# A change to a kernel

A Trainium2 kernel in raw Bass. Each change is traced through the code before it is run; then its result is given, and at the end why.

## The inputs

The reference program's inputs, by name, type and shape:

~~~text
x: float32 [4, 1024, 512]
ctx_1024: float32 [4, 1024, 512]
L0_attn_w_qkv: float32 [1536, 512]
L0_attn_b_qkv: float32 [1536]
L0_attn_w_out: float32 [512, 512]
L0_attn_b_out: float32 [512]
L0_xattn_W_out: float32 [512, 512]
L0_xattn_b_out: float32 [512]
L0_ffn_Wg: float32 [512, 8]
L0_ffn_A: float32 [8, 512, 16]
L0_ffn_B: float32 [8, 16, 512]
L1_attn_Wq: float32 [512, 512]
L1_attn_bq: float32 [512]
L1_attn_Wk: float32 [512, 512]
L1_attn_bk: float32 [512]
L1_attn_Wv: float32 [512, 512]
L1_attn_bv: float32 [512]
L1_xattn_wq: float32 [1024, 512]
L1_xattn_wk: float32 [1024, 512]
L1_xattn_wv: float32 [1024, 512]
L1_xattn_wo: float32 [512, 1024]
L1_ffn_weight: float8_e4m3fn [512, 512]
L1_ffn_weight_scale: float32 []
L1_ffn_bias: float32 [512]
~~~

## The kernel

This version passes the check below. Parts that the changes do not touch are left out, as marked.

~~~python
from contextlib import ExitStack
import concourse.bass as bass
from concourse import mybir
F32 = mybir.dt.float32
F16 = mybir.dt.float16
BF16 = mybir.dt.bfloat16
U8 = mybir.dt.uint8
U16 = mybir.dt.uint16
U32 = mybir.dt.uint32
F8 = mybir.dt.float8e4
ALU = mybir.AluOpType
ACT = mybir.ActivationFunctionType
X_AXIS = mybir.AxisListType.X
B = 4
S = 1024
D = 512
P = 128
NT = S // P
# ... lines 19 to 25 left out
def tokens_in(ap, b, t):
    return ap[bass.ds(b * S + t * P, P), :]
# ... lines 28 to 47 left out
        self.turn, self.x_turn = 0, 0
# ... lines 49 to 73 left out
        self.stored, self.turn = consts.stored, consts.turn * B
# ... lines 75 to 79 left out
class Norm(Residual):
    def __init__(self, nc, sb, sem, tag, consts, psum, width=S, first=0, slots=NT):
# ... lines 82 to 184 left out
def tokens_flip(pe, k, b, t, bank):
# ... lines 186 to 190 left out
    for c in range(2 * KC):
        p, at = divmod(c, KC)
        last = pe.transpose(k.n.psum[:, bank, :].bitcast(F16)[:, c * P:(c + 1) * P],
                            k.halves[:, slot, p, at * P:(at + 1) * P], k.n.consts.ident_h[:, :])
# ... lines 195 to 202 left out
def tokens_keep(sp, k, b, t, by_tensor=False):
# ... lines 204 to 273 left out
def stream_rows(sp, n, x_in, x_out, k, before=None, beside=None, by_tensor=False):
# ... lines 275 to 364 left out
def square_jobs(pair, dram, cols=D):
# ... lines 366 to 404 left out
GR = P // DH
# ... lines 406 to 408 left out
class LocalHeads:
# ... lines 410 to 431 left out
    def unit(self, u):
        tile, at = divmod(u, self.per_tile)
        return tile, (at // 2) * self.chunks, at % 2
# ... lines 435 to 503 left out
    def weigh(self, pe, b, u, ahead):
# ... lines 505 to 509 left out
        for g in range(self.chunks):
            for j in range(2):
                head, at = GR * (g0 + g) + 2 * s + j, g * 2 + j
                if self.blocks == 2:
                    parts = [(i, at, tile - 1 + i) for i in range(self.first_key(u) // P, 2)]
                else:
                    parts = [(at // 4, at % 4, tile)]
                terms = [(*part, p, q) for part in parts for p, q in TERMS]
                for n, (i, slot, block, p, q) in enumerate(terms):
                    last = pe.matmul(self.psum[:, WEIGH_BANK, at * VC:(at + 1) * VC],
# ... lines 520 to 522 left out
    def tensor(self, pe, b, ahead, before_tile=None):
# ... lines 524 to 527 left out
        for step in range(self.units + 2):
            if step + 2 < self.units:
                pe.wait_ge(self.exped, self.heads * (self.units * b + step + 1))
                tile, at = divmod(step + 2, self.per_tile)
                if at == 0 and before_tile is not None:
# ... lines 533 to 603 left out
NW = -(-S // QW)
PADDED = QW * (NW - 1) + P
SQ = PADDED
def window_attention(nc, consts, psum, x_in, x_out, dram):
    stack, sb, sem = scoped(nc)
    with stack:
# ... lines 610 to 640 left out
        real_cols = slice(HALF_WIN, HALF_WIN + S)
        def item_bank(i):
            return (i + 4) % 8
        def item(i):
            if i < QK_ITEMS:
                m, half = (i % (2 * KC)) // 2, i % 2
                first = half * 512 + (HALF_WIN if i >= QK_ITEMS // 2 else 0)
# ... lines 648 to 652 left out
        with nc.Block() as block:
# ... lines 654 to 664 left out
            def _(pool):
                for part in range(2):
                    for edge in (slice(0, HALF_WIN), slice(HALF_WIN + S, PADDED)):
                        pool.memset(n.xt[part][:, :, edge], 0.0).then_inc(pads_ready, 1)
                for part in range(2):
                    for edge in (slice(0, HALF_WIN), slice(HALF_WIN + S, PADDED)):
                        pool.memset(kt[part][:, :, edge], 0.0)
                    pool.memset(qt[part][:, :, S:SQ], 0.0)
# ... lines 673 to 694 left out
            def _(pe):
                pe.wait_ge(pads_ready, 4)
                def project(b, i):
# ... lines 698 to 704 left out
                    if i < QK_ITEMS:
                        m, half = (i % (2 * KC)) // 2, i % 2
                        wt = wq if i < QK_ITEMS // 2 else wk
                        cols = slice(HALF_WIN + half * 512, HALF_WIN + half * 512 + 512)
# ... lines 709 to 774 left out
def block_attention(nc, consts, psum, x_in, x_out, dram):
    stack, sb, sem = scoped(nc)
    with stack:
# ... lines 778 to 784 left out
        kt_stage, v_stage = sb("ba_kt_stage", [P, KC, S], F32), sb("ba_v_stage", [P, NT, D], F32)
# ... lines 786 to 791 left out
        def load_context(sp, b, tiles, loaded):
            cols = slice(tiles[0] * P, (tiles[-1] + 1) * P)
            sp.dma_start(kt_stage[:, :, cols], dram["ctx_t"][b * D:(b + 1) * D, cols]
                         .rearrange("(k p) s -> p k s", p=P)).then_inc(loaded, 16)
            sp.dma_start(v_stage[:, tiles[0]:tiles[-1] + 1, :], dram["ctx"][b * S + tiles[0] * P:b * S + (tiles[-1] + 1) * P, :]
                         .rearrange("(t p) d -> p t d", p=P)).then_inc(loaded, 16)
        mask = sb("ba_mask", [P, 4 * P], BF16)
        kt = [sb(f"ba_kt{p}", [P, KC, S], F16) for p in range(2)]
        v = [sb(f"ba_v{p}", [P, NT, H, VC], F16) for p in range(2)]
        ot = [sb(f"ba_ot{p}", [P, KC, S], F16) for p in range(2)]
# ... lines 802 to 821 left out
        with nc.Block() as block:
            @block.sync
            def _(sp):
                def keep_context(b):
                    sp.wait_ge(ctx_lo, PIECES * NT * (b + 1))
                    for p in range(2):
                        sp.dma_start(dram["ctx_parts"][p][b * P:(b + 1) * P, :],
                                     kt[p][:, :, :].rearrange("p k s -> p (k s)")).then_inc(kept, 16)
                def before(b, follows):
                    keep_context(b)
                    if follows:
                        load_context(sp, b + 1, range(NT), ctx_loaded)
# ... lines 834 to 837 left out
                load_context(sp, 0, range(EARLY), ctx_begun)
                for t in range(1, EARLY):
                    a.load(sp, 0, t)
                load_context(sp, 0, range(EARLY, NT), ctx_loaded)
# ... lines 842 to 850 left out
            def _(pool):
# ... lines 852 to 865 left out
                def split_wide(m, i):
                    full = cw[:, i, :]
                    if m < 3:
                        c, half = i // 2, i % 2
                        out = [cw_parts[p][:, :].rearrange("p (j k c) -> p j k c", k=KC, c=P)[:, 4 * half:4 * half + 4, c, :]
# ... lines 871 to 880 left out
                def store_wide(m):
                    pool.wait_ge(cw_step, 3 * 2 * KC * (m + 1))
                    for p in range(2):
# ... lines 884 to 887 left out
                        else:
                            pool.dma_start(dram["ca_wo"][:, p * PAIRS * D:(p + 1) * PAIRS * D],
# ... lines 890 to 968 left out
def expert_ffn(nc, consts, psum, x_in, x_out, dram):
    stack, sb, sem = scoped(nc)
    with stack:
# ... lines 972 to 980 left out
        before = sb("ef_before", [P, E, E], F32)
# ... lines 982 to 986 left out
        hwt = [sb(f"ef_hwt{p}", [P, 1, S], F16) for p in range(2)]
# ... lines 988 to 1158 left out
def band_attention(nc, consts, psum, x_in, x_out, dram):
    stack, sb, sem = scoped(nc)
    with stack:
# ... lines 1162 to 1172 left out
        qt = [sb(f"bd_qt{p}", [P, KC, S], F16) for p in range(2)]
# ... lines 1174 to 1194 left out
        VS, QS = NT, 2 * KC
        ITEMS = VS + QS
        ROW = 3 * P
        def item(i):
            if i < VS:
                return [v[p][:, i, :] for p in range(2)], 1 / WS
            m, half = (i - VS) // 2, i % 2
            return [qt[p][:, m, half * 512:(half + 1) * 512] for p in range(2)], qscale
        def blocks(t):
            return [kb for kb in (t - 1, t, t + 1) if 0 <= kb < NT]
        with nc.Block() as block:
# ... lines 1206 to 1244 left out
            def _(pe):
                pe.wait_ge(ready, 2)
                def project(b, i):
# ... lines 1248 to 1251 left out
                    if i < VS:
# ... lines 1253 to 1256 left out
                    else:
                        if i == VS:
                            pe.wait_ge(mm_lo, KC)
                        m, half = (i - VS) // 2, i % 2
                        for c, p, q in terms:
                            last = pe.matmul(bank, mm[p][:, c, m * P:(m + 1) * P],
                                             a.tiles(q, b, 4 * half, 4 * half + 4)[:, :, c, :],
                                             start=((c, p, q) == terms[0]), stop=((c, p, q) == terms[-1]))
                    last.then_inc(projected, 1)
                def merge_weights():
                    pe.wait_ge(w_lo, 3)
                    pe.wait_ge(proj_lo, VS)
# ... lines 1269 to 1275 left out
                    for at, (pair, which) in enumerate([(wk, 0)] * KC + [(wq, 1)] * KC):
                        c = at % KC
                        for k, p, q in terms:
                            pe.matmul(psum[:, 0, at:at + 1], pair[p][:, k, c * P:(c + 1) * P],
# ... lines 1280 to 1286 left out
                def score(t):
                    kbs = blocks(t)
                    bank = psum[:, t % 2, :]
                    for k in range(KC):
                        for p, q in TERMS:
                            if (k, p, q) == (KC - 1, *TERMS[-1]):
                                for kb, m in ((t - 1, behind), (t + 1, ahead)):
                                    if kb in kbs:
                                        at = kbs.index(kb) * P
                                        pe.matmul(bank[:, at:at + P], consts.ident_b[:, :], m[:, :],
# ... lines 1297 to 1320 left out
                def sequence(b, ahead):
                    for i in range(ITEMS):
                        if b == 0 and i == VS:
# ... lines 1324 to 1337 left out
            def _(act):
# ... lines 1339 to 1347 left out
                def sequence(b, ahead):
                    for i in range(ITEMS):
# ... lines 1350 to 1353 left out
                        if b == 0 and i == VS:
# ... lines 1355 to 1359 left out
                        if i < VS:
                            act.activation(out[0], psum[:, i % 4, :], ACT.Copy, scale=scale).then_inc(proj_hi, 1)
                        else:
                            m = (i - VS) // 2
                            if i >= VS + 2:
# ... lines 1365 to 1367 left out
                            act.wait_ge(full_ready, QS * b + i - VS + 1)
# ... lines 1369 to 1389 left out
            def _(dve):
                def maxima(b, t):
                    dve.wait_ge(scored, NT * b + t + 1)
                    at = slice(t % 2, t % 2 + 1)
                    dve.tensor_scalar(row_const[:, at], psum[:, t % 2, ROW:ROW + 1], qscale, q_const[:, 0:1],
                                      ALU.mult, ALU.add).then_inc(row_ready, 1)
                    dve.tensor_reduce(out=neg_max[:, at], in_=psum[:, t % 2, 0:len(blocks(t)) * P],
# ... lines 1397 to 1399 left out
                    dve.tensor_scalar(shift[:, at], neg_max[:, at], row_const[:, at], row_const[:, at],
# ... lines 1401 to 1403 left out
                    dve.wait_ge(biased, NT * b + t + 1)
                    dve.wait_ge(weighted, NT * b + t + 1)
                    dve.scalar_tensor_tensor(out=rows, in0=psum[:, 4 + t % 2, :],
                                             scalar=total[:, t % 2:t % 2 + 1], in1=rows,
                                             op0=ALU.mult, op1=ALU.add).then_inc(n.res_ready, 1)
                def weight_low(m):
                    dve.wait_ge(w_hi, m + 1)
                    parts = WEIGHTS[m][0]
                    dve.scalar_tensor_tensor(out=parts[1][:, :, :], in0=w_stage[:, m, :, :], scalar=WS, in1=parts[0][:, :, :],
                                             op0=ALU.mult, op1=ALU.subtract).then_inc(w_lo, 1)
                def merged_low():
                    for c in range(KC):
                        dve.wait_ge(mm_hi, c + 1)
                        dve.scalar_tensor_tensor(out=mm[1][:, c, :], in0=psum[:, 4 + c, :], scalar=1 / WS, in1=mm[0][:, c, :],
                                                 op0=ALU.mult, op1=ALU.subtract).then_inc(mm_lo, 1)
                    dve.wait_ge(vec_hi, 1)
                    dve.scalar_tensor_tensor(out=row_w[1][:, :], in0=psum[:, 0, KC:2 * KC], scalar=1 / WS, in1=row_w[0][:, :],
                                             op0=ALU.mult, op1=ALU.subtract).then_inc(vec_ready, 1)
                    dve.tensor_scalar(q_shift[:, :], psum[:, 0, 0:KC], qscale / WS, 1.0, ALU.mult, ALU.mult).then_inc(vec_ready, 1)
                    dve.tensor_scalar(q_const[:, :], psum[:, 0, 2 * KC:2 * KC + 1], qscale / WS, 1.0,
                                      ALU.mult, ALU.mult).then_inc(vec_ready, 1)
                def sequence(b, ahead):
                    for i in range(ITEMS):
                        if b == 0 and i == 2:
                            weight_low(1)
                        if b == 0 and i == 4:
                            weight_low(2)
                        if b == 0 and i == VS:
                            merged_low()
                        if b >= 1 and i == 0:
                            tokens_rows(dve, k, b - 1, NT - 1)
                        out, scale = item(i)
                        dve.wait_ge(proj_hi, ITEMS * b + i + 1)
                        if i < VS:
                            dve.scalar_tensor_tensor(out=out[1], in0=psum[:, i % 4, :], scalar=scale, in1=out[0],
                                                     op0=ALU.mult, op1=ALU.subtract).then_inc(proj_lo, 1)
                        else:
                            dve.tensor_tensor(out[1], full[:, i % 2, :], out[0], ALU.subtract).then_inc(proj_lo, 1)
                    maxima(b, 0)
                    for t in range(NT):
                        m = len(blocks(t))
                        if t >= 1:
                            residual(b, t - 1)
                        if t + 1 < NT:
                            maxima(b, t + 1)
                        dve.wait_ge(exped, NT * b + t + 1)
                        dve.reciprocal(total[:, t % 2:t % 2 + 1], total[:, t % 2:t % 2 + 1]).then_inc(inverted, 1)
                        dve.wait_ge(flip_hi, NT * b + t + 1)
                        dve.tensor_tensor(pt[1][:, t % 2, 0:m, :],
                                          psum[:, 2 + t % 2, 0:m * P].rearrange("p (i c) -> p i c", c=P),
                                          pt[0][:, t % 2, 0:m, :], ALU.subtract).then_inc(flip_lo, 1)
                        if t >= 1:
                            tokens_moments(dve, k, b, t - 1)
                        if t >= 2:
                            tokens_rows(dve, k, b, t - 2)
                    dve.wait_ge(inverted, NT * (b + 1))
                    residual(b, NT - 1)
                    tokens_moments(dve, k, b, NT - 1)
                    for t in range(NT - 2, NT if not ahead else NT - 1):
                        tokens_rows(dve, k, b, t)
                weight_low(0)
                dve.wait_ge(cols_hi, 1)
                dve.scalar_tensor_tensor(out=b_parts[1][:, :, :], in0=b_cols[:, :, :], scalar=WS, in1=b_parts[0][:, :, :],
                                         op0=ALU.mult, op1=ALU.subtract).then_inc(cols_lo, 1)
                sequences(dve, sequence)
HX = 16
DX = 64
PAIRS = HX // 2
HALF = 512
SLOTS = 3
P_SCALE = 2.0 ** 14
OT_SLOTS = PAIRS + 3
EARLY_PAIRS = PAIRS - 2
def cross_attention(nc, consts, psum, x_in, x_out, dram):
    stack, sb, sem = scoped(nc)
    with stack:
        wo = [sb(f"ca_wo{p}", [P, PAIRS, D], F16) for p in range(2)]
        n = Residual(sb, sem, "ca", consts, psum)
        a = Arrivals(sb, sem, "ca", dram["ca_tokens"])
        ct = [sb(f"ca_ct{p}", [P, KC, S], F16) for p in range(2)]
# ... lines 1484 to 1492 stand in the diff
                         dram["ca_w"][pair * P:(pair + 1) * P, :]).then_inc(w_loaded[turn % 2], 16)
        qt = [[sb(f"ca_qt{a}{p}", [P, S], F16) for p in range(2)] for a in range(2)]
        kt = [[sb(f"ca_kt{a}{p}", [P, S], F16) for p in range(2)] for a in range(2)]
        v = [[sb(f"ca_v{a}{p}", [P, NT, 2 * DX], F16) for p in range(2)] for a in range(2)]
        probs = sb("ca_probs", [P, SLOTS, S], F32)
        halves = sb("ca_halves", [P, SLOTS, 2, S], F16)
        pt = sb("ca_pt", [P, 4, 2, 2 * NT, P], F16)
        neg_max, total = sb("ca_neg_max", [P, SLOTS], F32), sb("ca_total", [P, SLOTS], F32)
        inv = sb("ca_inv", [P, SLOTS], F32)
        ot = [sb(f"ca_ot{p}", [P, OT_SLOTS, S], F16) for p in range(2)]
        qk_projected, qk_hi, qk_lo = sem("ca_qk_projected"), sem("ca_qk_hi"), sem("ca_qk_lo")
        v_projected, v_hi, v_lo = sem("ca_v_projected"), sem("ca_v_hi"), sem("ca_v_lo")
        scored, maxed, exped = sem("ca_scored"), sem("ca_maxed"), sem("ca_exped")
        minus_filled, shrunk, inverted = sem("ca_minus_filled"), sem("ca_shrunk"), sem("ca_inverted")
        split_hi, split_lo = sem("ca_split_hi"), sem("ca_split_lo")
        turned = [sem(f"ca_turned{i}") for i in range(SLOTS)]
        weighted, ot_hi, ot_lo = sem("ca_weighted"), sem("ca_ot_hi"), sem("ca_ot_lo")
        out_projected = sem("ca_out_projected")
        partly_projected, partly_added = sem("ca_partly_projected"), sem("ca_partly_added")
        qscale = 1.0 / (WS * DX ** 0.5)
        QK, VS = 4, 2
        BATCH = NT * PAIRS
        STEPS = BATCH * B
        LAST = STEPS + 4
# ... lines 1517 to 1523 stand in the diff
        def tile_step(b, t):
            return BATCH * (b + 1) + ((2, 5, 10, 13, 18, 21, 26, 29)[t] if b + 1 < B else t - 2)
        qk_at = {item_step(turn, i): (turn, i) for turn in range(1, TURNS) for i in range(QK)}
        v_at = {item_step(turn, QK + i): (turn, i) for turn in range(1, TURNS) for i in range(VS)}
        tile_at = {tile_step(b, t): (b, t) for b in range(B) for t in range(NT)}
        partly_at = {STEPS - 10 + t: t for t in range(NT)}
        store_at = {step + 2: tile for step, tile in tile_at.items()}
        reload_at = {step + 3: tile for step, tile in tile_at.items()}
        def turned_by(i):
            return 16 * (i // SLOTS + 1)
        def qk_item(turn, i, bank):
            a = turn % 2
            out = kt[a] if i < 2 else qt[a]
            return [out[p][:, (i % 2) * HALF:(i % 2 + 1) * HALF] for p in range(2)], \
                psum[:, bank, :], (1 / WS if i < 2 else qscale)
        def v_item(turn, i, bank):
            return [v[turn % 2][p][:, 4 * i:4 * i + 4, :] for p in range(2)], \
                psum[:, bank, :].rearrange("p (t c) -> p t c", c=2 * DX)
        def scores(i):
            slot = i % SLOTS
            return psum[:, 2 * slot:2 * slot + 2, :].rearrange("p a c -> p (a c)")
        def out_parts(g):
            turn, at = divmod(g, 4)
            return [ot[p][:, turn % OT_SLOTS, at * 2 * P:(at + 1) * 2 * P] for p in range(2)]
        with nc.Block() as block:
# ... lines 1549 to 1556 stand in the diff
                for t in range(NT):
                    load_residual(sp, n, x_in, 0, t)
                for p in range(2):
                    sp.dma_start(wo[p][:, :, :].rearrange("p k n -> p (k n)"),
                                 dram["ca_wo"][:, p * PAIRS * D:(p + 1) * PAIRS * D]).then_inc(wo_loaded, 16)
                for step in range(STEPS + 9):
                    b, s = divmod(step, BATCH)
                    turn = step // NT
                    if step % NT == 4 and turn + 2 < TURNS:
# ... lines 1566 to 1578 stand in the diff
                            sp.wait_ge(weighted, (step - 4) // 2 + 1)
                        for h in range(2):
                            i = 2 * step + h
                            sp.wait_ge(split_lo, i + 1)
                            sp.dma_start_transpose(pt[:, step % 4, h, :, :],
                                                   halves[:, i % SLOTS, :, :].rearrange("p q s -> p (q s)")
                                                   ).then_inc(turned[i % SLOTS], 16)
                    if step in store_at:
                        sb_, t = store_at[step]
                        sp.wait_ge(n.res_ready, NT * sb_ + t + 1)
                        sp.dma_start(tokens_in(x_out, sb_, t), n.ring[:, t % n.slots, :]).then_inc(n.stored[t], 16)
                    if step in reload_at:
                        rb, t = reload_at[step]
                        if rb + 1 < B:
                            sp.wait_ge(n.stored[t], 16 * rb + 16 * (n.turn + 1))
                            load_residual(sp, n, x_in, rb + 1, t)
                for t in range(NT):
                    sp.wait_ge(n.stored[t], 16 * (B - 1) + 16 * (n.turn + 1))
            @block.gpsimd
            def _(pool):
                pool.memset(minus_one[:, :], -1.0).then_inc(minus_filled, 1)
                pool.wait_ge(minus_filled, 1)
                for step in range(STEPS):
                    for h in range(2):
                        i = 2 * step + h
                        at = slice(i % SLOTS, i % SLOTS + 1)
                        pool.wait_ge(exped, i + 1)
                        pool.tensor_scalar(inv[:, at], total[:, at], 1 / P_SCALE, 1.0,
                                           ALU.mult, ALU.mult).then_inc(shrunk, 1)
                        pool.wait_ge(shrunk, i + 1)
                        pool.tensor_tensor(inv[:, at], inv[:, at], minus_one[:, :], ALU.pow).then_inc(inverted, 1)
            @block.tensor
            def _(pe):
                def project_qk(turn, i, bank):
                    m, half = (1 if i < 2 else 0), i % 2
                    for j, (k, (p, q)) in enumerate((k, term) for k in range(KC) for term in TERMS):
                        if i < 2:
                            source = ct[q][:, k, half * HALF:(half + 1) * HALF]
                        else:
                            source = a.tiles(q, 0, 4 * half, 4 * half + 4)[:, :, k, :]
                        last = pe.matmul(psum[:, bank, :], w[:, turn % 2, m, p, k, :], source,
                                         start=(j == 0), stop=(j == 3 * KC - 1))
                    last.then_inc(qk_projected, 1)
                def project_v(turn, i, bank):
                    for s in range(4):
                        t, cols = 4 * i + s, slice(s * P, (s + 1) * P)
                        for j, (k, (p, q)) in enumerate((k, term) for k in range(KC) for term in TERMS):
                            last = pe.matmul(psum[:, bank, cols], ct[p][:, k, t * P:(t + 1) * P],
                                             w[:, turn % 2, 2, q, k, :], start=(j == 0), stop=(j == 3 * KC - 1))
                    last.then_inc(v_projected, 1)
                def score(step):
                    a, t = (step // NT) % 2, step % NT
                    for half in range(2):
                        for j, (p, q) in enumerate(TERMS):
                            for h in range(2):
                                r = slice(DX * h, DX * (h + 1))
                                last = pe.matmul(psum[:, 2 * ((2 * step + h) % SLOTS) + half, :],
                                                 qt[a][p][r, t * P:(t + 1) * P],
                                                 kt[a][q][r, half * HALF:(half + 1) * HALF],
                                                 start=(j == 0), stop=(j == 2))
                    last.then_inc(scored, 1)
                def weigh(g, half):
                    turn = g // 4
                    if half == 0:
                        if g >= 1:
                            pe.wait_ge(ot_lo, g)
                        for i in range(4 * g + 1, 4 * g + 4):
                            pe.wait_ge(turned[i % SLOTS], turned_by(i))
                    pe.wait_ge(v_lo, VS * turn + half + 1)
                    first = (2 * g) % 4
                    for kb in range(4 * half, 4 * half + 4):
                        for p, q in TERMS:
                            for h in range(2):
                                r = slice(DX * h, DX * (h + 1))
                                last = pe.matmul(psum[r, OUT_BANK, 0:2 * P], v[turn % 2][q][:, kb, r],
                                                 pt[:, first:first + 2, h, NT * p + kb, :],
                                                 start=(kb == 0 and (p, q) == TERMS[0]),
                                                 stop=(kb == NT - 1 and (p, q) == TERMS[-1]))
                    if half == 1:
                        last.then_inc(weighted, 1)
                def spare_free(step):
                    pe.wait_ge(qk_lo, QK + sum(1 for at in qk_at if at < step))
                    pe.wait_ge(v_lo, VS + sum(1 for at in v_at if at < step))
                    tiles = sum(1 for at in tile_at if at < step)
                    if tiles:
                        pe.wait_ge(n.res_ready, tiles)
                    begun = sum(1 for at in partly_at if at < step)
                    if begun:
                        pe.wait_ge(partly_added, begun)
                def out_product(b, t, pairs):
                    terms = [(pair, p, q) for pair in pairs for p, q in TERMS]
                    for pair, p, q in terms:
                        last = pe.matmul(psum[:, SPARE, :], ot[p][:, (PAIRS * b + pair) % OT_SLOTS, t * P:(t + 1) * P],
                                         wo[q][:, pair, :], start=((pair, p, q) == terms[0]),
                                         stop=((pair, p, q) == terms[-1]))
                    return last
                def beside(step):
                    if step in v_at:
                        turn, i = v_at[step]
                        spare_free(step)
                        project_v(turn, i, SPARE)
                    if step in qk_at:
# ... lines 1681 to 1687 stand in the diff
                                a.wait(pe, turn // PAIRS, t)
                        project_qk(turn, i, SPARE)
                    if step in tile_at:
                        b, t = tile_at[step]
                        spare_free(step)
                        pe.wait_ge(wo_loaded, 32)
                        pe.wait_ge(ot_lo, GROUPS * b + GROUPS - 4 + t // 2 + 1)
                        out_product(b, t, range(PAIRS) if b + 1 < B else range(EARLY_PAIRS, PAIRS)).then_inc(out_projected, 1)
                    if step in partly_at:
                        spare_free(step)
                        pe.wait_ge(wo_loaded, 32)
# ... lines 1699 to 1705 stand in the diff
                            a.wait(pe, 0, t)
                    project_qk(0, i, 2 + i)
                for i in range(VS):
                    project_v(0, i, i)
                pe.wait_ge(qk_lo, QK)
                pe.wait_ge(v_lo, VS)
                score(0)
                for step in range(LAST + 2):
                    if step + 1 < STEPS:
                        following = step + 1
                        if following % NT == 0:
                            pe.wait_ge(qk_lo, QK * (following // NT) + 3)
                        if following % NT == NT // 2:
                            pe.wait_ge(qk_lo, QK * (following // NT) + 4)
                        pe.wait_ge(exped, 2 * step + 1)
                        score(following)
                    if step % 2 == 0:
                        if 4 <= step <= LAST - 2:
                            weigh((step - 4) // 2, 1)
                        beside(step)
                    else:
                        beside(step)
                        if 3 <= step < LAST - 2:
                            weigh((step - 3) // 2, 0)
            @block.scalar
            def _(act):
                def high_item(step):
                    if step in v_at:
                        turn, i = v_at[step]
                        out, source = v_item(turn, i, SPARE)
                        act.wait_ge(v_projected, VS * turn + i + 1)
                        act.activation(out[0], source, ACT.Copy, scale=1 / WS).then_inc(v_hi, 1)
                    if step in qk_at:
                        turn, i = qk_at[step]
                        out, source, scale = qk_item(turn, i, SPARE)
                        act.wait_ge(qk_projected, QK * turn + i + 1)
                        act.activation(out[0], source, ACT.Copy, scale=scale).then_inc(qk_hi, 1)
                def exponential(i):
                    slot = i % SLOTS
                    act.wait_ge(maxed, i + 1)
                    if i >= SLOTS:
                        act.wait_ge(split_lo, i - SLOTS + 1)
                    act.activation(probs[:, slot, :], scores(i), ACT.Exp, bias=neg_max[:, slot:slot + 1],
                                   accum_out=total[:, slot:slot + 1]).then_inc(exped, 1)
                def high_half(i):
                    slot = i % SLOTS
                    act.wait_ge(inverted, i + 1)
                    if i >= SLOTS:
                        act.wait_ge(turned[slot], turned_by(i - SLOTS))
                    act.activation(halves[:, slot, 0, :], probs[:, slot, :], ACT.Copy,
                                   scale=inv[:, slot:slot + 1]).then_inc(split_hi, 1)
                def out_high(g):
                    act.wait_ge(weighted, g + 1)
                    last_use = g // 4 - OT_SLOTS
                    if last_use >= 0:
                        act.wait_ge(out_projected, NT * (last_use // PAIRS) + 2 * (g % 4) + 2)
                    act.activation(out_parts(g)[0], psum[:, OUT_BANK, 0:2 * P], ACT.Copy,
                                   scale=1 / P_SCALE).then_inc(ot_hi, 1)
                for i in range(QK):
                    out, source, scale = qk_item(0, i, 2 + i)
                    act.wait_ge(qk_projected, i + 1)
                    act.activation(out[0], source, ACT.Copy, scale=scale).then_inc(qk_hi, 1)
                for i in range(VS):
                    out, source = v_item(0, i, i)
                    act.wait_ge(v_projected, i + 1)
                    act.activation(out[0], source, ACT.Copy, scale=1 / WS).then_inc(v_hi, 1)
                for step in range(LAST + 1):
                    if step < STEPS:
                        exponential(2 * step)
                    if 1 <= step <= STEPS:
                        high_half(2 * step - 1)
                    if step >= 1:
                        high_item(step - 1)
                    if step < STEPS:
                        exponential(2 * step + 1)
                        high_half(2 * step)
                    if step % 2 == 0 and 4 <= step <= LAST - 2:
                        out_high((step - 4) // 2)
            @block.vector
            def _(dve):
                def low_item(step):
                    if step in v_at:
                        turn, i = v_at[step]
                        out, source = v_item(turn, i, SPARE)
                        dve.wait_ge(v_hi, VS * turn + i + 1)
                        dve.scalar_tensor_tensor(out=out[1], in0=source, scalar=1 / WS, in1=out[0],
                                                 op0=ALU.mult, op1=ALU.subtract).then_inc(v_lo, 1)
                    if step in qk_at:
                        turn, i = qk_at[step]
                        out, source, scale = qk_item(turn, i, SPARE)
                        dve.wait_ge(qk_hi, QK * turn + i + 1)
# ... lines 1797 to 1828 left out
                for i in range(QK):
# ... lines 1830 to 1833 left out
                for i in range(VS):
# ... lines 1835 to 1856 left out
def fp8_ffn(nc, consts, psum, x_in, x_out, dram):
    stack, sb, sem = scoped(nc)
    with stack:
# ... lines 1860 to 1872 left out
        qt = sb("ff_qt", [P, KC, S], BF16)
# ... lines 1874 to 2050 left out
def program(nc, dram, subs):
    stack, sb, sem = scoped(nc)
    with stack:
        psum = stack.enter_context(nc.psum_tensor("banks", [P, 8, 512], F32))
        consts = constants(nc, sb, sem)
        dram["ctx_parts"] = [nc.dram_tensor(f"ctx_part{p}", (B * P, KC * S), F16, kind="Internal").ap()
                             for p in range(2)]
        for name in ("ba", "ef", "bd", "ca"):
            dram[f"{name}_tokens"] = nc.dram_tensor(f"{name}_tokens", (B * P, 2 * NT * KC * P), F16, kind="Internal").ap()
        dram["ca_wo"] = nc.dram_tensor("ca_wo_parts", (P, 2 * PAIRS * D), F16, kind="Internal").ap()
        dram["ca_w"] = nc.dram_tensor("ca_w_parts", (PAIRS * P, 6 * KC * P), F16, kind="Internal").ap()
        x_in = dram["x"]
        for i, name in enumerate(subs):
            consts.turn = i
            x_out = dram["out"] if i == len(subs) - 1 else \
                nc.dram_tensor(f"x_after_{name}", (B * S, D), F32, kind="Internal").ap()
# ... lines 2067 to 2071 left out
def kernel(x, ctx_1024, L0_attn_w_qkv, L0_attn_b_qkv, L0_attn_w_out, L0_attn_b_out, L0_xattn_W_out,
# ... lines 2073 to 2080 left out
    arrays = {
        "x": np.asarray(x).reshape(B * S, D),
        "l0_wq": qkv[0], "l0_wk": qkv[1], "l0_wv": qkv[2], "l0_wo": np.asarray(L0_attn_w_out).T,
        "l0_bqk": b_qkv[0:2].reshape(2, KC, P).transpose(2, 0, 1).reshape(P, 2 * KC), "l0_bv": b_qkv[2], "l0_bo": np.asarray(L0_attn_b_out).reshape(1, D),
        "ctx": np.asarray(ctx_1024).reshape(B * S, D),
        "ctx_t": np.asarray(ctx_1024).transpose(0, 2, 1).reshape(B * D, S),
# ... lines 2087 to 2100 left out
    dram = {k: nc.dram_tensor(f"in_{k}", a.shape, mybir.dt.from_np(a.dtype), kind="ExternalInput").ap()
            for k, a in arrays.items()}
    dram["out"] = nc.dram_tensor("out", (B * S, D), F32, kind="ExternalOutput").ap()
    program(nc, dram, ALL)
    got = run_bass_kernel_spmd(nc, [{f"in_{k}": a for k, a in arrays.items()}], core_ids=[0])
    return got.results[0]["out"].reshape(B, S, D)
~~~

## The check

Each version is built for the chip and then run in the instruction-level simulator with its race detector on. The run must end, and the outputs must be finite and agree with the reference within bounds. A version can fail by a data race, a semaphore race, a deadlock, NaN or inf, wrong values, a read of memory that it has not written, or a refusal by the build. The simulator fills memory that was never written with NaN and refuses most reads of bytes that still belong to an earlier tile.

## Change 1, to the kernel above

~~~diff
--- before.py
+++ after.py
@@ -1484,9 +1484,11 @@
         w = sb("ca_w", [P, 2, 3, 2, KC, P], F16)
         minus_one = sb("ca_minus_one", [P, 1], F32)
         ct_loaded, wo_loaded, w_loaded = sem("ca_ct_loaded"), sem("ca_wo_loaded"), [sem(f"ca_stream_loaded{i}") for i in range(2)]
-        def load_context(sp, b, p):
-            sp.dma_start(ct[p][:, :, :].rearrange("p k s -> p (k s)"),
-                         dram["ctx_parts"][p][b * P:(b + 1) * P, :]).then_inc(ct_loaded, 16)
+        def load_context(sp, b, half):
+            for p in range(2):
+                sp.dma_start(ct[p][:, :, half * HALF:(half + 1) * HALF],
+                             dram["ctx_parts"][p][b * P:(b + 1) * P, :].rearrange("p (k s) -> p k s", s=S)
+                             [:, :, half * HALF:(half + 1) * HALF]).then_inc(ct_loaded, 16)
         def load_weights(sp, turn):
             pair = turn % PAIRS
             sp.dma_start(w[:, turn % 2, :, :, :, :].rearrange("p m q k c -> p (m q k c)"),
@@ -1517,7 +1519,7 @@
         TURNS = PAIRS * B
         GROUPS = BATCH // 2
         OUT_BANK, SPARE = 6, 7
-        AT = {0: (2, 3, 4, 6, 5, 7), PAIRS - 1: (0, 1, 2, 3, 4, 5)}
+        AT = {0: (2, 3, 4, 6, 5, 7), PAIRS - 1: (0, 2, 4, 5, 1, 3)}
         def item_step(turn, i):
             at = AT.get(turn % PAIRS, (0, 1, 3, 4, 6, 7)) if turn > 3 else (0, 1, 3, 4, 6, 7)
             return NT * (turn - 1) + at[i]
@@ -1549,8 +1551,8 @@
             @block.sync
             def _(sp):
                 load_weights(sp, 0)
-                for p in range(2):
-                    load_context(sp, 0, p)
+                for half in range(2):
+                    load_context(sp, 0, half)
                 for t in range(NT):
                     a.load(sp, 0, t)
                 load_weights(sp, 1)
@@ -1566,13 +1568,15 @@
                         sp.wait_ge(qk_projected, QK * (turn + 1))
                         sp.wait_ge(v_projected, VS * (turn + 1))
                         load_weights(sp, turn + 2)
-                    if b + 1 < B and s in (BATCH - 10, BATCH - 9):
-                        sp.wait_ge(qk_projected, QK * PAIRS * (b + 1))
-                        sp.wait_ge(v_projected, VS * PAIRS * (b + 1))
-                        load_context(sp, b + 1, s - (BATCH - 10))
-                    if b + 1 < B and BATCH - 10 <= s < BATCH - 6:
-                        sp.wait_ge(qk_projected, QK * PAIRS * (b + 1))
-                        for t in range(2 * (s - (BATCH - 10)), 2 * (s - (BATCH - 10)) + 2):
+                    if b + 1 < B and s in (BATCH - 14, BATCH - 12):
+                        half = (s - (BATCH - 14)) // 2
+                        sp.wait_ge(qk_projected, QK * (PAIRS * b + PAIRS - 1) + half + 1)
+                        sp.wait_ge(v_projected, VS * (PAIRS * b + PAIRS - 1) + half + 1)
+                        load_context(sp, b + 1, half)
+                    if b + 1 < B and BATCH - 11 <= s < BATCH - 7:
+                        at = s - (BATCH - 11)
+                        sp.wait_ge(qk_projected, QK * (PAIRS * b + PAIRS - 1) + 3 + at // 2)
+                        for t in range(2 * at, 2 * at + 2):
                             a.load(sp, b + 1, t)
                     if step < STEPS:
                         if step >= 4:
@@ -1681,7 +1685,7 @@
                         turn, i = qk_at[step]
                         spare_free(step)
                         if i == 0:
-                            pe.wait_ge(ct_loaded, 32 * (turn // PAIRS + 1))
+                            pe.wait_ge(ct_loaded, 64 * (turn // PAIRS + 1))
                             pe.wait_ge(w_loaded[turn % 2], 16 * (turn // 2 + 1))
                         if turn % PAIRS == 0 and i >= 2:
                             for t in range(4 * (i - 2), 4 * (i - 2) + 4):
@@ -1699,7 +1703,7 @@
                         pe.wait_ge(ot_lo, GROUPS * (B - 1) + 4 * EARLY_PAIRS)
                         out_product(B - 1, partly_at[step], range(EARLY_PAIRS)).then_inc(partly_projected, 1)
                 pe.wait_ge(w_loaded[0], 16)
-                pe.wait_ge(ct_loaded, 32)
+                pe.wait_ge(ct_loaded, 64)
                 for i in range(QK):
                     if i >= 2:
                         for t in range(4 * (i - 2), 4 * (i - 2) + 4):
~~~

### Trace

1. The diff, hunk by hunk.
 - `load_context(sp, b, half)` now moves one 512-column half of both `ct` parts, +16 on `ct_loaded` for each of two DMAs.
 - `AT[PAIRS - 1]` goes from (0,1,2,3,4,5) to (0,2,4,5,1,3). It moves the steps of `qk_at`/`v_at` for turns 7, 15, 23 and 31, hence uses of bank 7, `kt`, `qt`, `v`.
 - The prologue loads halves 0 and 1.
 - SP reloads the context at s = 50 and 52, and tokens at s = 53..56, with finer waits on `qk_projected` and `v_projected`.
 - The PE waits on `ct_loaded` become 64 per batch, in two places.

2. The DMA shapes. The destination `ct[p][:, :, half*512:...]` is [128, KC, 512] with dim 0 as partitions. The source is a DRAM row of KC*S, viewed as (k s) and cut to the same columns. KC = D/P = 4 follows from 512/128. Shapes agree, F16 on both sides, with a contiguous last dim. The two prologue halves write every column of both parts, so nothing stays unwritten.

3. The `ct_loaded` count. Prologue: 2 halves * 2 parts * 16 = 64. Each later batch adds 64. Turn 8 waits 64*(8//8+1) = 128 and turn 24 waits 256, the full totals in each case. Can a partial sum of one DMA stand in for another? Only the full total satisfies the wait, and batch 1 DMAs are issued only after turn 7's projections, which follow the passed wait of 64. The counts hold.

4. Does the context reload overwrite columns still to be read? Turn 7 starts at step 48: qk0 48, v0 49, qk1 50, v1 51, qk2 52, qk3 53. Columns 0..511 of `ct` are read by qk0 (`i < 2`, half 0) and v0 (t = 0..3). SP at s=50 waits `qk_projected` 4*7+1 = 29 and `v_projected` 2*7+1 = 15, exactly those. At s=52 it waits 30 and 16, covering qk1 and v1. Matmuls complete in program order, so each count implies all earlier ones. Safe.

5. Tokens. at=0,1 wait 31 (qk2 done) and load tiles 0..3; at=2,3 wait 32 (qk3 done) and load tiles 4..7. qk2 reads tiles 0..3, qk3 reads 4..7. Turn 8's qk2 is at step 56+4 = 60, after the loads at 53..56 and behind `a.wait`. The body of `a.load` is left out.

6. Can SP block the work it waits for? At s=50 SP has issued transposes through step 49. PE step 49 needs `exped` 99, whose Act side needs `split_lo` 96, hence the transpose of i=92 (step 46). v0 also needs `spare_free(49)`, whose `qk_lo` comes after Act's `high_half(97)`, needing the transpose of i=94 (step 47). At s=53, PE step 52 needs v1's low part, after `high_half(103)`, which needs i=100 (step 50, issued). No cycle appears here.

7. Bank 7 collisions. Tile steps in a batch are at 2..29, partly steps at 246..253, turn 31 items at 240..245, and turn 8 items at 58..63. None shares a step with turn 7's 48..53. `spare_free` counts every earlier item, and the six offsets are distinct.

8. The destinations of the moved items. qk1, qk2 and qk3 move later; the first score of turn 7, `following` = 56, waits `qk_lo` 31 at PE step 55, and qk2 is at 52. The fourth part is waited for at `following` = 60. Both arrive.

9. v0 moves earlier, from +4 to +1. Who still reads `v[7 % 2]` = `v[1]`? Turn 5 uses it, with g = 20..23. From `weigh((step - 3) // 2, 0)` on odd steps, g=23 half 0 runs at step 49; from `weigh((step - 4) // 2, 1)`, half 1 runs at step 50. Half 0 reads `v[1][q][:, kb, r]` for kb 0..3. v0 of turn 7 writes `v[1][p][:, 0:4, :]`, the same bytes.

10. The order at PE step 49 (odd): `beside(step)` first, so `project_v(7, 0, SPARE)` fires `v_projected` to 15, and only then `weigh(23, 0)`. Act in its step 50 does `exponential(100)`, `high_half(99)`, then `high_item(49)`, which waits `v_projected` 15 and writes `v[1][0][:, 0:4, :]`. Does anything before that write imply that `weigh(23, 0)` has finished reading?
 - `exponential(100)` waits `maxed` 101, which the score of step 50 feeds; PE issues it at step 49 before `beside`. It also waits `split_lo` 98.
 - `high_half(99)` waits `inverted` 100 and the transpose of i=96, issued at SP step 48 behind `weighted` 23, i.e. `weigh(22, 1)` at PE step 48.
 - The first PE signals after `weigh(23, 0)` are `scored` 52 and `weighted` 24, both in PE step 50.

11. Could the left-out DVE lines wait on one of those? `score(51)` in PE step 50 waits `exped` 101, i.e. `exponential(100)`, which needs `maxed` 101 and `split_lo` 98. If DVE held either back for `scored` 52 or `weighted` 24, PE and Act would wait on each other. So no hidden wait can put the read before this write by that route; Act's own waits are all printed.

12. The old offset, +4, put v0 at step 52, behind half 1 at step 50 in PE order, so `v_projected` itself ordered the write after the reads. v1 at +3 (step 51) is still behind half 1 at 50. Only v0 is exposed, in turns 7, 15, 23 and 31. The DVE write of `v[1][1]` follows `v_hi`; whether DVE has another wait by then is in left-out lines, but the Act write suffices.

13. Weighing: context and token reloads, counts and progress hold. The unordered pair is Act's write of `ca_v10` blocks 0..3 against PE's `weigh(23, 0)` reads of them. It needs no unusual schedule to be unordered; wrong values could follow, but the race detector would be expected to report it first.

Verdict before the run: it fails with a data race (chance of passing: 4 in 100).

### Result

The version failed with a data race.

~~~text
RaceCondition: Single-core race (core 0)
WRITE(ca_v10) without proper synchronization with prior op READ(ca_v10) which is PE instruction #18933, but this WRITE is only synchronized with PE instructions through #18928.
Prior Instruction I-37331 :  PE Matmult out=[dt.float32@banks_set+3072:[[4096, 64], [1, 256]]] in=[dt.float16@ca_pt_set+9216:[[16384, 128], [4096, 2], [1, 128]], dt.float16@ca_v10_set:[[1024, 128], [1, 64]]] start_tensor_calc=False stop_tensor_calc=False tile_size=(128, 64) tile_position=(0, 0) 
Current Instruction I-51466 : ACT Activation wait:S[ca_v_projected]>=15 out=[dt.float16@ca_v10_set:[[1024, 128], [1, 512]]] in=[dt.float32@banks_set+3584:[[4096, 128], [1, 512]], 0, 0.015625, 0] func=ActivationFunctionType.Copy  update:S[ca_v_hi]++1
~~~

## Trying a fix

Steps 9 and 10 found this. Act's ca_v_projected >= 15 write covers PE only through #18928, whereas READ #18933 belongs to weigh(23, 0), issued afterwards. v0 must follow that weigh; exchanging its offset with qk1's orders it after half 1 at PE step 50.

~~~diff
--- before.py
+++ after.py
@@ -1520,5 +1520,5 @@
         GROUPS = BATCH // 2
         OUT_BANK, SPARE = 6, 7
-        AT = {0: (2, 3, 4, 6, 5, 7), PAIRS - 1: (0, 2, 4, 5, 1, 3)}
+        AT = {0: (2, 3, 4, 6, 5, 7), PAIRS - 1: (0, 1, 4, 5, 2, 3)}
         def item_step(turn, i):
             at = AT.get(turn % PAIRS, (0, 1, 3, 4, 6, 7)) if turn > 3 else (0, 1, 3, 4, 6, 7)
~~~

At PE step 50 weigh(23, 1) precedes beside, so v_projected 15 follows every read of v[1] by turn 5. qk1 returns to its old offset 1. The new risk is SP at s=50 waiting for v0 of that same step; its printed chain needs transposes only through step 48 or 49. Reload counts still cover both halves' readers. Left-out DVE order and a.load keep some doubt. Chance of passing: 88 in 100.

The patched version passed the check.

The run confirms that the fault is cured in the simulator; the patched version was not run on a chip. One offset exchange keeps the split reloads and puts v0 two steps earlier than the kernel had it; it gives up the later qk1 and one step of v0's advance. SP's reload at s=50 now awaits v0 of PE step 50. Turns 15, 23 and 31 share the entry, so it mends them too.

## Why change 1 failed

A semaphore covers only work issued before its increment; the code and the message decide this. Before the change, v0 stood behind both halves of the older group in PE order, so its own increment protected them. The Trainium skill's overview calls unsynchronised access by independent engines a real hazard, so a chip could feed turn 7's values to turn 5; not run.

The trace in hindsight. The forecast before the first run was right. Steps 9 to 11 decided it, and they hold. The message shows that no hidden DVE wait orders the Act write; it says nothing of the DVE write of `v[1][1]`, which step 12 left open. Step 3 is false in "batch 1 DMAs are issued only after turn 7's projections": half 0 waits only for `qk_projected` 29 and `v_projected` 15, before qk1 and v1 at the changed offsets; its count of 64 still holds. Step 7's "Tile steps in a batch are at 2..29" is false for the last batch, where `tile_step` gives 254..261; those share no step with the moved items either, so its conclusion stands. Step 5 leaned on the unseen bodies of `a.load` and `a.wait`, and step 6 had only part of the DVE lines for its no-cycle claim. The patched version passed with the reload lines of the change as they were, so no second fault showed there with the new offsets.

To carry over. When a projection into a double-buffered tile is moved earlier in a step table, check on the PE queue whether its semaphore increment now precedes the last matmuls that read the old contents, including the different odd and even orders of `beside` and `weigh`. If it does, either the projection goes behind those matmuls, as in the fix here, or each engine that writes the tile needs another wait that covers them, directly or through another engine's increment.
